# A change to a kernel

A Trainium2 kernel in raw Bass. Each change is traced through the code before it is run; then its result is given, and at the end why.

## The inputs

From the reference program:

~~~python
kernel_name = 'mk_adaln_attn_ffn_d2_seqx_r8_dee0a3'
~~~

The reference program's inputs, by name, type and shape:

~~~text
x: float32 [32, 32, 512]
cond_512: float32 [32, 64]
L0_cond_weights: float32 [4, 32, 32, 3]
L0_cond_biases: float32 [4, 32]
L0_cond_mod_w: float32 [4, 32, 64]
L0_cond_mod_b: float32 [4, 32]
L0_attn_Wqkv: float32 [6144, 512]
L0_attn_Wo: float32 [512, 4096]
L0_cond2_weights: float32 [4, 32, 32, 3]
L0_cond2_biases: float32 [4, 32]
L0_cond2_mod_w: float32 [4, 32, 64]
L0_cond2_mod_b: float32 [4, 32]
L0_ffn_weight: float32 [512, 512]
L0_ffn_lora_A: float32 [8, 512, 16]
L0_ffn_lora_B: float32 [8, 16, 512]
L0_ffn_gw1: float32 [32, 512]
L0_ffn_gb1: float32 [32]
L0_ffn_ln_gamma: float32 [32]
L0_ffn_ln_beta: float32 [32]
L0_ffn_gw2: float32 [8, 32]
L0_ffn_gb2: float32 [8]
L1_cond_weights: float32 [4, 32, 32, 3]
L1_cond_biases: float32 [4, 32]
L1_cond_mod_w: float32 [4, 32, 64]
L1_cond_mod_b: float32 [4, 32]
L1_attn_wq_a: float32 [128, 512]
L1_attn_q_a_ln_w: float32 [128]
L1_attn_wq_b: float32 [4096, 128]
L1_attn_wkv_a: float32 [96, 512]
L1_attn_kv_a_ln_w: float32 [32]
L1_attn_wkv_b: float32 [6144, 32]
L1_attn_wo: float32 [512, 4096]
L1_cond2_weights: float32 [4, 32, 32, 3]
L1_cond2_biases: float32 [4, 32]
L1_cond2_mod_w: float32 [4, 32, 64]
L1_cond2_mod_b: float32 [4, 32]
L1_ffn_W_base: float32 [512, 512]
L1_ffn_b_base: float32 [512]
L1_ffn_W_router: float32 [8, 512]
L1_ffn_A: float32 [8, 16, 512]
L1_ffn_B: float32 [8, 512, 16]
~~~

## The kernel

This version passes the check below. Parts that the changes do not touch are left out, as marked.

~~~python
import math
from contextlib import ExitStack
import numpy as np
import concourse.bass as bass
from concourse import mybir
F32 = mybir.dt.float32
F32R = mybir.dt.float32r
ACT = mybir.ActivationFunctionType
ALU = mybir.AluOpType
AX = mybir.AxisListType
B, C, L = 32, 32, 512
P = 128
# ... lines 13 to 20 left out
NET, LAYER, TAPS = 4, 4, 3
STYLE = 64
CONV_SCALE = 1.0 / float(np.sqrt(C * TAPS ** 2))
# ... lines 24 to 45 left out
NBLKS = NFWD + len(FIRST_ROWS)
# ... lines 47 to 55 left out
def placements():
# ... lines 57 to 60 left out
    for base, count, at_row, at_col in ((ADJ_D1, 4, 0, -3), (ADJ_D2, 4, 4, 0), (ADJ_D1C2, 2, 4, -1), (ADJ_D2C1, 2, 0, 0)):
        for r in range(R):
            pos = [3 - (at_row - r) + 2 * (at_col + j) for j in range(count)]
            js = [j for j in range(count) if 0 <= pos[j] < 6]
# ... lines 65 to 101 left out
NE, RANK, TOPK = 8, 16, 2
# ... lines 103 to 107 left out
QA, LAT, ROT, NOPE, VD = 128, 32, 64, 64, 128
# ... lines 109 to 111 left out
def yarn_tables():
    dim, base, factor, orig_max = ROT, 10000.0, 128.0, 1024
# ... lines 114 to 121 left out
    inv = extra / factor * (1.0 - keep) + extra * keep
# ... lines 123 to 130 left out
class Chain:
    def __init__(self, eng, sem):
        self.eng, self.sem, self.n = eng, sem, 0
    def mark(self, ins):
        self.n = self.n + 1
        ins.then_inc(self.sem, 1)
    def wait(self):
        self.eng.wait_ge(self.sem, self.n)
    def link(self, ins):
        self.mark(ins)
        self.wait()
def build(nc, a, out):
    ctx = ExitStack()
    with ctx:
# ... lines 145 to 152 left out
        def sem(name):
            return ctx.enter_context(nc.semaphore(name))
        ps = ctx.enter_context(nc.psum_tensor("ps", [P, 8, 512], F32))
# ... lines 156 to 158 left out
        in_scale = sb("in_scale", [P, NET, B])
        mid_scale = sb("mid_scale", [P, NET, LAYER, B])
# ... lines 161 to 230 left out
        ones = sb("ones", [P, P])
# ... lines 232 to 241 left out
        factor = flat_at(w_l0, 7168 + NET * LAYER * TAPS * C, TAPS, NBLKS)
# ... lines 243 to 317 left out
        count = ffn.take(2, 2 * NE)
# ... lines 319 to 351 left out
        q1_odd = beside.take(GQ, TOK)
        flat = beside.take(2, 16, C)
        q_lat = beside.take(GQ, TOK)
        q1 = [att1.take(GQ, TOK), q1_odd]
        qa_hi = rounded("qa_hi", [P, TOK], "arena", QA_AT)
        qa_lo = rounded("qa_lo", [P, TOK], "w_l0", 8 * TOK)
        wql_hi = rounded("wql_hi", [P, 2, GQ, 4 * LAT], "arena", WQL_AT)
        wql_lo = rounded("wql_lo", [P, 2, GQ, 4 * LAT], "xt", 3 * TOK)
        wq_hi = rounded("wq_hi", [P, NH // GQ, GQ * 2 * ROT], "w_l0", sp0.at)
        wq_lo = rounded("wq_lo", [P, NH // GQ, GQ * 2 * ROT], "arena", 0)
        kernel_parts[3][2] = q1_odd.rearrange("p g n -> p (g n)")
        stage1 = acts[:, 0:R * WPART]
        assert R * WPART + GQ * R * P <= NACT
        rows_dram = nc.dram_tensor("kernel_rows", (NET, KERNEL_ROWS, C, SPAN), F32).ap()
        edge_dram = nc.dram_tensor("edge_tokens", (2, 2, R * TOK), F32).ap()
        level_dram = nc.dram_tensor("level_rows", (2, NET * B, C), F32).ap()
        att1b = Region()
        att1b.at = att1.at - GQ * TOK
        wo1 = [att1b.take(GQ, R * P), att1b.take(GQ, R * P), wo1_last]
        probs1_t = fresh[:, :, :, :].rearrange("p b r c -> p (b r c)").rearrange(
            "p (a g j q) -> p a g j q", a=NTILE, g=GQ, j=G)
        made = fresh[:, :, :, :].rearrange("p b r c -> p (b r c)")
        w_nope = made[:, 0:2048].rearrange("p (a b) -> p a b", a=16)
        w_kb = made[:, 2048:3072].rearrange("p (a b) -> p a b", a=16)
        w_v = made[:, 3072:4096].rearrange("p (a b) -> p a b", a=NH)
        APPLY = (4, 5, 0)
        EDGE = (6, 7), (2, 3)
        COMPOSE = 6
        TURN = [6, 7]
        HEADS = 4
        HEADS1 = (5, 0)
# ... lines 383 to 388 stand in the diff
        s_style = sem("style_product_done")
        s_sq = sem("squared_scales_ready")
        s_demod = sem("demod_sums_done")
        s_sqrt = sem("demod_roots_ready")
        s_scales = sem("scales_ready")
        s_wblk = [sem(f"net{n}_edge_blocks_ready") for n in range(NET)]
        s_wrep = [sem("net0_replicated_taps_loaded"), sem("replicated_taps_loaded")]
        s_fscale = sem("first_row_scales_ready")
        s_hzero = sem("kernel_zeros_made")
        s_wst0 = [sem(f"l0_first_weights{r}_loaded") for r in range(R)]
        s_wturn = sem("turned_taps_ready")
        s_up = sem("upsampling_taps_ready")
        s_adj = sem("adjoint_blocks_placed")
        s_firsts = sem("first_blocks_ready")
        s_gen0 = sem("net0_first_rows_ready")
        s_gen = sem("first_rows_ready")
        s_cmp = sem("kernel_tile_done")
        s_cev = sem("kernel_tile_scaled")
        s_est = [sem(f"net{n}_kernel_rows_stored") for n in range(NET)]
        s_kern = [sem(f"net{n}_kernel_loaded") for n in range(NET)]
        s_level = sem("level_product_done")
        s_levelc = sem("level_step_ready")
        s_lturned = sem("levels_turned")
        s_lstore = sem("levels_stored")
        s_e0 = sem("edge_inputs_ready")
        s_ep = sem("edge_product_done")
        s_ev = sem("edge_values_ready")
        s_eout = sem("edge_outputs_copied")
        s_edram = sem("edge_outputs_kept")
        s_esplit = sem("edge_outputs_split")
        s_apply = sem("applied_group_done")
# ... lines 420 to 424 left out
        dve_steps = sem("dve_steps")
# ... lines 426 to 517 left out
        def ring_tile(name, left, count):
            ring_at[name] = len(ring_left) % 3
            ring_left.append((left, count))
# ... lines 521 to 541 left out
        def ring1_tile(name, left, count):
            ring1_at[name] = (1, 2, 6, 7)[len(ring1_left) % 4]
            ring1_left.append((left, count))
# ... lines 545 to 550 left out
                for n in range(8):
                    ring1_tile(("l", 1, n), s1_lat, 8 + n + 1)
            for k in range(8 if i + 2 < 8 else 0):
                ring1_tile(("q", i + 2, k), s1_rot, 8 * (i + 2) + k + 1)
        def latent(i):
            return xt[:, i, :] if i < R else late[:, i - R, :]
        def heads_of(j, low=False):
            h = (h_lo if low else h_hi).rearrange("d g (m j q) -> d m g j q", m=4, j=G)
            return h[:, :, :, j, :], ps[:, HEADS + j, :].rearrange("d (m g q) -> d m g q", m=4, g=GQ)
        def conv_blocks(eng, ch, tmp, net, layer, ready):
            n, b = NBLK[layer], BLK0[layer]
            acc = wblk[:, (net + 1) % NET, b:b + n, :]
            t = tmp[:, 0:n * C].rearrange("p (n c) -> p n c", c=C)
            for k in range(TAPS):
                w = wrep[:, net * LAYER + layer, k, :].unsqueeze(1).broadcast_to([P, n, C])
                f = factor[:, k, b:b + n].unsqueeze(2).broadcast_to([P, n, C])
                ch.link(eng.tensor_tensor(acc if k == 0 else t, w, f, ALU.mult))
                if k:
                    last = eng.tensor_tensor(acc, acc, t, ALU.add)
                    if k < TAPS - 1:
                        ch.link(last)
            last.then_inc(ready, 1)
        def first_half_rows(eng, net, h, ready):
            for chunk in range(2):
                dst = first_rows[:, net % 2, chunk, h * HALF:(h + 1) * HALF].rearrange("p (b o) -> p b o", o=C)
                last = eng.tensor_tensor(dst, firsts[:, net, chunk, :].unsqueeze(1).broadcast_to([P, HB, C]),
                                         mid_scale[:, net, 2, h * HB:(h + 1) * HB].unsqueeze(2)
                                         .broadcast_to([P, HB, C]), ALU.mult)
            last.then_inc(ready, 1)
        @block.sync
        def _(sp):
# ... lines 582 to 588 stand in the diff
            sp.dma_start(ident[:, :], a["ident"]).then_inc(s_setup, 16)
            for i in range(NGROUP // 2):
                pair = slice(2 * i * G, 2 * (i + 1) * G)
                sp.dma_start(stream[:, pair, 1:T + 1], a["x"][:, pair, :]).then_inc(s_stream[i], 16)
            sp.dma_start(rope0[:, :, :], a["rope0"]).then_inc(s_const_loaded, 16)
            sp.dma_start(causal[:, :], a["causal"]).then_inc(s_const_loaded, 16)
            sp.dma_start(rank_const[:, :], a["rank"]).then_inc(s_const_loaded, 16)
            def store_rows(net):
                big, mid = kern_e[net % 2], kern_mid[net % 2]
                sp.wait_ge(s_cev, NCMP * net + 12)
                sp.dma_start(rows_dram[net, 8:12].rearrange("m c x -> (m c) x"), big[:, 0, :]).then_inc(s_est[net], 16)
                sp.dma_start(rows_dram[net, 3:7].rearrange("m c x -> (m c) x"), big[:, 1, :]).then_inc(s_est[net], 16)
                sp.wait_ge(s_cev, NCMP * net + 13)
                for h in range(2):
                    sp.dma_start(rows_dram[net, 7, :, h * HALF:(h + 1) * HALF], mid[h * C:(h + 1) * C, :])\
                        .then_inc(s_est[net], 16)
            def load_kernel(net, group):
                for pi in range(R):
                    r0, r1 = (pi if group == 0 else 0), (pi + 1 if group == 2 else R)
                    m = 3 + 4 * group - pi
                    dst = kernel_parts[net][group][pi * C:(pi + 1) * C, :].rearrange("c (m x) -> c m x", m=R)
                    sp.dma_start(dst[:, r0:r1, :], rows_dram[net, m + r0:m + r1].rearrange("m c x -> c m x"))\
                        .then_inc(s_kern[net], 16)
            def load_levels(net):
                src = level_dram[:, net * B:(net + 1) * B, :].rearrange("w b c -> w (b c)")
                sp.dma_start(levels[net], src.unsqueeze(0).broadcast_to([P, 2, SPAN])).then_inc(s_kern[net], 16)
            def load_first(r):
                sp.wait_ge(s_cmp, NCMP * (r + 1))
                sp.dma_start(stage1[:, r * WPART:(r + 1) * WPART], a["w_qkv"][0][:, r, :]).then_inc(s_wst0[r], 16)
            store_rows(0)
            sp.wait_ge(s_est[0], 64)
# ... lines 620 to 637 left out
            def keep_edges(net):
# ... lines 639 to 646 left out
                for side in range(2):
                    rows = slice(side * B, (side + 1) * B)
# ... lines 649 to 654 left out
            def patch(net):
                keep_edges(net)
                sp.wait_ge(s_edram, 160 + 32 * net)
                ends = slice(0, T, T - 1)
                for h in range(2):
                    toks = slice(h * HALF, (h + 1) * HALF)
# ... lines 661 to 688 left out
            for i in range(2):
                pair = slice(i * HB, (i + 1) * HB)
# ... lines 691 to 711 left out
            sp.dma_start(wq1[:, :, ROT:ROT + ROT // 2], a["a1_pe"][:, :, ROT // 2:ROT]).then_inc(s1_w, 16)
            sp.dma_start(wq1[:, :, ROT + ROT // 2:2 * ROT], a["a1_pe"][:, :, 0:ROT // 2]).then_inc(s1_w, 16)
            sp.dma_start(a1_ln[:, 0, :], a["a1_ln"]).then_inc(s1_w, 16)
            sp.dma_start(rope1r, a["rope1r"]).then_inc(s1_w, 16)
            sp.dma_start(rope1c, a["rope1c"]).then_inc(s1_w, 16)
            sp.wait_ge(s_back[1], NGROUP)
            sp.dma_start(w_nope, a["a1_nope"]).then_inc(s1_wm, 16)
            sp.dma_start(w_kb, a["a1_kb"]).then_inc(s1_wm, 16)
            sp.dma_start(w_v, a["a1_v"]).then_inc(s1_wm, 16)
            for i in range(2):
                sp.dma_start(wo1[i], a["a1_wo"][i]).then_inc(s1_wo[i], 16)
            patch(2)
            for i in range(2, 8):
                if i > 2:
                    sp.wait_ge(s1_wc, i - 2)
                sp.dma_start(wo1[i % 3], a["a1_wo"][i]).then_inc(s1_wo[i % 3], 16)
            sp.dma_start(f1_in, a["f1_in"]).then_inc(s_fw[1], 16)
            sp.dma_start(f1_out, a["f1_out"]).then_inc(s_fw[1], 16)
            sp.dma_start(f1_bias[:, 0, :], a["f1_bias"]).then_inc(s_fw[1], 16)
            sp.dma_start(f1_main, a["f1_main"]).then_inc(s_fw[1], 16)
            sp.wait_ge(s1_pv, 16)
            load_kernel(3, 1)
            sp.wait_ge(s_hzero, 6)
            load_kernel(3, 0)
            sp.wait_ge(s_hzero, 7)
            load_kernel(3, 2)
            load_levels(3)
            patch(3)
            for i in range(NGROUP // 2):
                pair = slice(2 * i * G, 2 * (i + 1) * G)
# ... lines 742 to 750 stand in the diff
                          start=True, stop=True).then_inc(s_style, 1)
            def demod(nets, bank):
                for net in nets:
# ... lines 754 to 761 stand in the diff
            def adjoint(net, first, count=4):
                return adj[:, net, first:first + count, :].rearrange("p n c -> p (n c)")
            tile_n = [0]
            def kernel_bank():
                k = tile_n[0]
                tile_n[0] = k + 1
                if k >= COMPOSE:
                    pe.wait_ge(s_cev, k - COMPOSE + 1)
                return ps[:, k % COMPOSE, :]
            def columns(h):
                return slice(h * HALF, (h + 1) * HALF)
            def kernel_third(net):
                pe.wait_ge(s_adj, 1 + 3 * min(net, 2))
                for h in range(2):
                    if net:
                        pe.wait_ge(s_gen, 2 * (net - 1) + h + 1)
                    else:
                        pe.wait_ge(s_gen0, h + 1)
                    for chunk, first in enumerate((ADJ_C1, ADJ_C2)):
                        pe.matmul(kernel_bank(), adjoint(net, first), first_rows[:, net % 2, chunk, columns(h)],
                                  start=True, stop=True).then_inc(s_cmp, 1)
            def kernel_second(net):
                pe.wait_ge(s_adj, 2 + 3 * min(net, 2))
                for h in range(2):
                    pe.wait_ge(s_cev, NCMP * net + 2 * h + 2)
                    c1, c2 = kern_c[:, 0, columns(h)], kern_c[:, 1, columns(h)]
                    d1, d2 = kernel_bank(), kernel_bank()
                    pe.matmul(d1, adjoint(net, ADJ_D1), c1, start=True, stop=True)
                    pe.matmul(d2, adjoint(net, ADJ_D2), c2, start=True, stop=True)
                    pe.matmul(d1[64:128], adjoint(net, ADJ_D1C2, 2), c2, **ADD).then_inc(s_cmp, 1)
                    pe.matmul(d2[0:64], adjoint(net, ADJ_D2C1, 2), c1, **ADD).then_inc(s_cmp, 1)
            def kernel_first(net):
                pe.wait_ge(s_adj, 3 + 3 * min(net, 2))
                for h in range(2):
                    pe.wait_ge(s_cev, NCMP * net + 4 + 2 * h + 2)
                    for chunk, first in enumerate((ADJ_E1, ADJ_E3)):
                        pe.matmul(kernel_bank(), adjoint(net, first), kern_d[:, chunk, columns(h)],
                                  start=True, stop=True).then_inc(s_cmp, 1)
                o = kernel_bank()
                for chunk, first in enumerate((ADJ_E2A, ADJ_E2B)):
                    for h in range(2):
                        last = pe.matmul(o[h * C:(h + 1) * C], adjoint(net, first, 1), kern_d[:, chunk, columns(h)],
                                         start=(chunk == 0), stop=(chunk == 1), skip_group_check=True)
                last.then_inc(s_cmp, 1)
# ... lines 806 to 812 left out
            def turn_levels():
                pe.wait_ge(s_setup, N_SETUP)
# ... lines 815 to 871 left out
            def turn_first(stage, half_ready, groups):
                for what, count in half_ready if groups[0] == 0 else ():
                    pe.wait_ge(what, count)
                for g in groups:
                    turn(stage, g)
            def conv(net, all_ready):
                turns = {1: (4, 5), 2: (6, 7)}
                for g in range(NGROUP):
                    for what, count in all_ready if g == 1 else ():
                        pe.wait_ge(what, count)
                    for t in turns.get(g, ()) if net else ():
                        turn(net - 1, t)
                    if g == 0:
                        pe.wait_ge(s_kern[net], 16 * 13)
                        if net == 0:
                            pe.wait_ge(s_cev, NCMP * NET)
                    if net:
                        pe.wait_ge(s_added[net - 1], g + 1)
                    elif g % 2 == 0:
                        pe.wait_ge(s_stream[g // 2], 16)
                    if net == 0:
                        apply(net, g)
                        if g == 0:
                            edge_layer(net, 3)
                        if g == 1:
                            edge_turn(net)
                        continue
                    if g in (3, 4):
                        edge_layer(net, 2 * (g - 3))
                        apply(net, g, range(2))
                        edge_layer(net, 2 * (g - 3) + 1)
                        apply(net, g, range(2, 4))
                        continue
                    if g == 5:
                        edge_turn(net)
                    apply(net, g)
                pe.wait_ge(s_scaled, 8 * net + 6)
            kernel_third(0)
            kernel_second(0)
            pe.wait_ge(s_sq, 2)
            demod(range(1, NET), 7)
# ... lines 913 to 926 stand in the diff
            kernel_second(3)
            edge_layer(0, 1)
            kernel_first(3)
            edge_layer(0, 2)
            def attention0():
                ring_n = [0]
                def ring(name):
                    n = ring_n[0]
                    ring_n[0] = n + 1
                    if n >= 3:
                        left, count = ring_left[n - 3]
                        pe.wait_ge(left, count)
                    return ring_at[name]
                def keys_queries(i, tiles):
                    for k in tiles:
                        bank = ring(("kq", i, k))
                        chunk, half = k % (1 + GQ), k // (1 + GQ)
                        cols = slice(chunk * HD, (chunk + 1) * HD)
                        for r in range(R):
                            if k == 0:
                                pe.wait_ge(s_wlo, R * part(i) + r + 1)
                            x_hi = xt_hi[:, r, half * HALF:(half + 1) * HALF]
                            x_lo = xt_lo[:, half * G:(half + 1) * G, r, :]
                            for n, (w, x) in enumerate(((w_hi, x_hi), (w_hi, x_lo), (w_lo, x_hi))):
                                last = pe.matmul(ps[:, bank, :], w[:, r, cols], x,
                                                 start=(r == 0 and n == 0), stop=(r == R - 1 and n == 2))
                        last.then_inc(s_qkv, 1)
                def values(i):
                    for v in range(4):
                        bank = ring(("v", i, v))
# ... lines 957 to 978 left out
                def pv(i, half):
# ... lines 980 to 987 left out
                    for q in range(4 * half, 4 * half + 4):
                        for j in range(G):
                            rows = slice(32 * j, 32 * j + 32)
# ... lines 991 to 1045 left out
            def ffn(n):
# ... lines 1047 to 1080 left out
                if n == 0:
                    pe.wait_ge(s_both, 1)
                    pe.matmul(ps[:, 2, 0:P], ones[:, :], both.rearrange("p m k e -> p (m k e)"),
# ... lines 1084 to 1097 left out
            def attention1():
# ... lines 1099 to 1149 left out
                def ring(name):
                    n = ring_n[0]
                    ring_n[0] = n + 1
                    if n >= 4:
                        left, count = ring1_left[n - 4]
                        pe.wait_ge(left, count)
# ... lines 1156 to 1161 left out
                def queries(i, tiles):
                    for k in tiles:
                        bank = ring(("q", i, k))
                        g, half = k // 2, k % 2
                        cols = slice(g * 2 * ROT, (g + 1) * 2 * ROT)
# ... lines 1167 to 1174 left out
                def scores(i):
                    rows = slice(32 * (i % 4), 32 * (i % 4) + 32)
# ... lines 1177 to 1252 left out
        def _(act):
# ... lines 1254 to 1256 left out
            act.wait_ge(s_const, 1)
            act.activation(warm, eps[:, 0:1], ACT.Sqrt)
            def roots(ns, bank):
                act.activation(dval[:, LAYER * ns.start:LAYER * ns.stop, :],
                               ps[:, bank, ns.start * P:ns.stop * P].rearrange("p (n b) -> p n b", b=B), ACT.Sqrt,
                               bias=eps[:, 0:1], scale=CONV_SCALE ** 2).then_inc(s_sqrt, 1)
            def place_taps(nets, table, source):
                for r, first, at, n in table:
                    rows = slice(r * C, (r + 1) * C)
# ... lines 1266 to 1273 left out
            roots(slice(0, 1), 4)
            for n, nets in enumerate((slice(0, 1), slice(1, 2), slice(2, NET))):
# ... lines 1276 to 1278 left out
                if n == 1:
                    act.wait_ge(s_demod, 2)
                    roots(slice(1, NET), 7)
# ... lines 1282 to 1383 left out
            def attention1():
# ... lines 1385 to 1438 left out
                def spread(i, t):
# ... lines 1440 to 1442 left out
                    for j in range(G):
                        q = slice(32 * j, 32 * j + 32)
# ... lines 1445 to 1483 left out
        def _(dve):
# ... lines 1485 to 1487 left out
            dve.memset(ones[:, :], 1.0)
            ch.link(dve.memset(ssq, 0.0))
            dve.memset(eps[:, :], CONV_EPS).then_inc(s_const, 1)
# ... lines 1491 to 1500 left out
            dve.tensor_tensor(wsum4.rearrange("i n (r o) -> i n r o", r=R), wsum.unsqueeze(2).broadcast_to(over_r),
                              wsq[:, :, 2, :].unsqueeze(2).broadcast_to(over_r), ALU.add)
            s4 = sval[:, :, :].rearrange("p (n l) b -> p n l b", l=LAYER)
            d4 = dval[:, :, :].rearrange("p (n l) b -> p n l b", l=LAYER)
            def styles(ns, bank):
                of = slice(LAYER * ns.start, LAYER * ns.stop)
                dve.wait_ge(s_style, min(ns.start, 1) + 1)
                ch.link(dve.transpose(sval[:, of].rearrange("p n b -> p (n b)"), ps[:, bank, ns.start * P:ns.stop * P]))
                ch.link(dve.tensor_tensor(sval[:, of], sval[:, of],
                                          modb[:, of].unsqueeze(2).broadcast_to([P, of.stop - of.start, B]), ALU.add))
                for layer in range(LAYER):
                    rows = slice(C * layer, C * layer + C)
                    last = dve.tensor_tensor(ssq[rows, ns, layer, :], s4[rows, ns, layer, :], s4[rows, ns, layer, :],
                                             ALU.mult)
                last.then_inc(s_sq, 1)
            def turn_taps(ns):
                of = slice(LAYER * ns.start, LAYER * ns.stop)
                dve.wait_ge(s_wrep[min(ns.start, 1)], 64)
                for k in range(TAPS):
                    dve.transpose(wturn.rearrange("p n l k c -> p (n l) k c")[:, of, TAPS - 1 - k, :], wrep[:, of, k, :])\
                        .then_inc(s_wturn, 1)
            def first_scales(ns):
                dve.wait_ge(s_sqrt, min(ns.start, 1) + 1)
                ch.link(dve.reciprocal(d4[:, ns, 2, :], d4[:, ns, 2, :]))
                last = dve.scalar_tensor_tensor(mid_scale[:, ns, 2, :], d4[:, ns, 2, :], CONV_SCALE, s4[:, ns, 3, :],
                                                ALU.mult, ALU.mult)
                if ns.start:
                    last.then_inc(s_fscale, 1)
                    return
                ch.link(last)
# ... lines 1531 to 1542 stand in the diff
                for h in range(2):
                    last = dve.tensor_copy(mid_in[h * C:(h + 1) * C, ns, :],
                                           in_scale[h * C:(h + 1) * C, ns, h * HB:(h + 1) * HB])
                ch.link(last)
            def layer_biases():
                nexts = (d4[:, :, 1, :], s4[:, :, 2, :], s4[:, :, 3, :])
                dve.wait_ge(s_setup, N_SETUP)
                ch.mark(dve.reciprocal(d4[:, :, 3, :], d4[:, :, 3, :]))
                ch.link(dve.tensor_scalar(cbias[:, :, 1], cbias[:, :, 1], 2.0, None, ALU.mult))
                dve.tensor_scalar(mid_scale[:, :, 3, :], d4[:, :, 3, :], CONV_SCALE, None, ALU.mult)
                for k in range(3):
                    ch.mark(dve.tensor_tensor(mid_bias[:, :, k, :], nexts[k],
                                              cbias[:, :, k].unsqueeze(2).broadcast_to([P, NET, B]), ALU.mult))
                ch.wait()
                dve.tensor_scalar(edge[:, :, :], mid_bias[:, :, 1, :], -0.125, None, ALU.mult).then_inc(s_scales, 1)
            def tap_sums():
                taps = wrep.rearrange("p (n l) k c -> p n l k c", l=LAYER)[0:C, :, 1:4]
                ch.link(dve.tensor_tensor(wsum_f[0:C], taps[:, :, :, 0, :], taps[:, :, :, 1, :], ALU.add))
                dve.tensor_tensor(wsum_f[0:C], wsum_f[0:C], taps[:, :, :, 2, :], ALU.add).then_inc(s_levelc, 1)
            def scaled_tiles(net, tiles):
                tables = [(kern_c, mid_scale[:, net, 1, :])] * 4 + [(kern_d, mid_scale[:, net, 0, :])] * 4 \
                    + [(kern_e[net % 2], in_scale[:, net, :])] * 4
                for t in tiles:
                    k = NCMP * net + t
                    dve.wait_ge(s_cmp, k + 1)
                    if t == 8 and net >= 2:
                        dve.wait_ge(s_est[net - 2], 64)
                    bank = ps[:, k % COMPOSE, :].rearrange("p (b o) -> p b o", o=C)
                    if t < 12:
                        dst, scale = tables[t]
                        chunk, h = t % 2, t // 2 % 2
                        dst = dst[:, chunk, h * HALF:(h + 1) * HALF].rearrange("p (b o) -> p b o", o=C)
                        scale = scale[:, h * HB:(h + 1) * HB].unsqueeze(2).broadcast_to([P, HB, C])
                    else:
                        bank = bank[0:2 * C]
                        dst = kern_mid[net % 2].rearrange("p (b o) -> p b o", o=C)
                        scale = mid_in[:, net, :].unsqueeze(2).broadcast_to([2 * C, HB, C])
                    dve.tensor_tensor(dst, bank, scale, ALU.mult).then_inc(s_cev, 1)
            def level_step(n):
                dve.wait_ge(s_level, n + 1)
                out = level[0:C, n]
                ch.link(dve.tensor_tensor(out, ps[0:C, 6, 0:NET * B].rearrange("p (n b) -> p n b", b=B),
                                          mid_scale[0:C, :, n + 1, :], ALU.mult))
                if n == 2:
                    dve.tensor_copy(level[0:C, 3], mid_scale[0:C, :, 3, :])
                bias = mid_bias[0:C, :, n + 1, :] if n < 2 else cbias[0:C, :, 3].unsqueeze(2).broadcast_to([C, NET, B])
# ... lines 1589 to 1615 stand in the diff
                    dve.wait_ge(s_kern[net], 16 * 13)
                if g >= 2:
                    dve.wait_ge(s_tok, 8 * net + g - 1)
                shape = [P, G, R, C]
                src = ps[:, APPLY[g % 3], :].rearrange("t (b r c) -> t b r c", b=G, r=R)
                factor_of = levels[net][:, 0, g * P:(g + 1) * P].rearrange("t (b c) -> t b c", c=C)
                dve.tensor_tensor(half_done[net][:, g % 2, :].rearrange("t (b r c) -> t b r c", b=G, r=R), src,
                                  factor_of.unsqueeze(2).broadcast_to(shape), ALU.mult).then_inc(s_scaled, 1)
            def split_group(g):
                dve.wait_ge(s_thi, g + 1)
                x = half_done[0][:, 2 + g % 2, :].rearrange("t (b r c) -> t b r c", b=G, r=R)
                dve.tensor_tensor(tokens_lo(g), x, tokens_hi(g).bitcast(F32), ALU.subtract).then_inc(s_tlo, 1)
            def edge_values(net, layer):
                dve.wait_ge(s_ep, 5 * net + layer + 1)
                shape = [P, 2, B, 2]
                if layer == 3:
                    for side in range(2):
                        src = ps[:, EDGE[net > 0][0], 0:P].rearrange("p (s b t) -> p s b t", s=2, t=2)[:, side, :, side]
                        ch.mark(dve.tensor_tensor(e4[:, side, :], src, mid_scale[:, net, 3, :], ALU.mult))
                    ch.wait()
                    dve.tensor_scalar(e4, e4, cbias[:, net, 3:4], None, ALU.add).then_inc(s_ev, 1)
                    return
                dsts = ([e1], [e2[:, 0], e2[:, 1]], [e3[:, 0], e3[:, 1]])[layer]
                scale = mid_scale[:, net, layer, :].unsqueeze(1).unsqueeze(3).broadcast_to(shape)
                bias = mid_bias[:, net, layer, :].unsqueeze(1).unsqueeze(3).broadcast_to(shape)
                for n, dst in enumerate(dsts):
                    src = ps[:, EDGE[net > 0][n], 0:P].rearrange("p (s b t) -> p s b t", s=2, t=2)
                    ch.mark(dve.tensor_tensor(dst[:, :, :, 1:3], src, scale, ALU.mult))
                ch.wait()
                for dst in dsts:
                    last = dve.tensor_tensor(dst[:, :, :, 1:3], dst[:, :, :, 1:3], bias, ALU.add)
                if layer == 1:
                    ch.link(last)
                    for end, rows in ((e2[0:32, 0, 0, :, 1], slice(0, 32)), (e2[96:128, 1, 1, :, 2], slice(96, 128))):
# ... lines 1650 to 1656 left out
            def conv(net):
                if net == 0:
                    for layer in range(3):
                        scaled_tiles(3, (range(4), range(4, 8), range(8, 13))[layer])
# ... lines 1661 to 1692 left out
            def attention0():
                cos = rope0[:, 0, :]
                sin = rope0[:, 1, :]
                def rotate(i, k):
# ... lines 1697 to 1703 left out
                    for h in range(2):
                        src, dst = slice(64 * h, 64 * h + 64), slice(64 - 64 * h, 128 - 64 * h)
# ... lines 1706 to 1708 left out
                def split_heads(i, half):
                    for j in range(G):
                        dve.wait_ge(s_hhi, 8 * i + 4 * half + j + 1)
                        high, made = heads_of(j)
                        low, _ = heads_of(j, True)
# ... lines 1714 to 1798 left out
            def gate0():
# ... lines 1800 to 1833 left out
                ch.link(dve.tensor_reduce(count[:, 0, :], ps[:, 2, 0:P].rearrange("p (m k) -> p k m", m=NTILE),
                                          AX.X, ALU.add))
                ch.link(dve.tensor_scalar(count[:, 1, :], count[:, 0, :], float(CAPACITY), LORA0, ALU.is_le, ALU.mult))
                for n, g in ((0, 5), (1, 6)):
                    hot = both[:, :, n, :]
                    ch.link(dve.tensor_tensor(hot, hot, per_tile(count[:, 1, n * NE:(n + 1) * NE]), ALU.mult))
# ... lines 1840 to 1878 left out
            def attention1():
# ... lines 1880 to 1890 left out
                ch.wait()
                for dst, x, y in zip(parts, (pe1, pe2, pe2, pe1), (cos, sin, cos, sin)):
                    ch.mark(dve.tensor_tensor(dst, x, y, ALU.mult))
                ch.wait()
# ... lines 1895 to 1909 left out
                for q in range(2):
                    dve.wait_ge(s1_turnc, q + 1)
                    cols = slice(q * HALF, (q + 1) * HALF)
# ... lines 1913 to 1968 left out
        def _(pool):
# ... lines 1970 to 1973 left out
            def first_taps(ns):
                shape = [P, ns.stop - ns.start, 2, C]
                pool.wait_ge(s_wrep[min(ns.start, 1)], 64)
                for k in range(TAPS):
                    w = wrep.rearrange("p (n l) k c -> p n l k c", l=LAYER)[:, ns, 3, k, :].unsqueeze(2).broadcast_to(shape)
                    f = factor[:, k, NFWD:].unsqueeze(1).unsqueeze(3).broadcast_to(shape)
                    ch.link(pool.tensor_tensor(first_tmp[:, ns] if k else firsts[:, ns], w, f, ALU.mult))
                    if k:
                        last = pool.tensor_tensor(firsts[:, ns], firsts[:, ns], first_tmp[:, ns], ALU.add)
# ... lines 1983 to 1985 left out
            def upsampled(n, ns):
                shape = [P, ns.stop - ns.start, 2, C]
                pool.wait_ge(s_wturn, 3 * n + 3)
                for m, blend in enumerate(BLEND):
                    ch.mark(pool.tensor_scalar(up_tmp[:, m, ns], wturn[:, ns, 1].rearrange("p n k c -> p n (k c)"),
                                               2 * blend, None, ALU.mult))
                ch.wait()
                for k in range(TAPS):
                    for m, j in enumerate((slice(k, k + 4, 3), slice(k + 1, k + 3))):
                        w = up_tmp[:, m, ns, k * C:(k + 1) * C].unsqueeze(2).broadcast_to(shape)
                        last = pool.tensor_tensor(upw[:, ns, j, :], upw[:, ns, j, :], w, ALU.add)
                        if k < TAPS - 1:
                            ch.mark(last)
                    if k < TAPS - 1:
                        ch.wait()
                last.then_inc(s_up, 1)
# ... lines 2002 to 2012 left out
            def edge_inputs(net):
# ... lines 2014 to 2018 left out
                for side, at in ((0, 1), (1, T - 1)):
                    last = pool.tensor_tensor(e0[:, side, :, 1:3], stream[:, :, at:at + 2],
                                              in_scale[:, net, :].unsqueeze(2).broadcast_to([P, B, 2]), ALU.mult)
                last.then_inc(s_e0, 1)
            def tokens(net, g):
                pool.wait_ge(s_scaled, 8 * net + g + 1)
                if net == 0 and g >= 2:
                    pool.wait_ge(s_thi, g - 1)
                    pool.wait_ge(s_tlo, g - 1)
                x = half_done[net][:, g % 2, :].rearrange("t (b r c) -> t b r c", b=G, r=R)
                bias = levels[net][:, 1, g * P:(g + 1) * P].rearrange("t (b c) -> t b c", c=C)\
                    .unsqueeze(2).broadcast_to([P, G, R, C])
                dst = tokens_of(g) if net else half_done[0][:, 2 + g % 2, :].rearrange("t (b r c) -> t b r c", b=G, r=R)
                pool.tensor_tensor(dst, x, bias, ALU.add).then_inc(s_tok, 1)
            def first_half(net):
                pool.wait_ge(s_fscale, 1)
                if net >= 2:
                    pool.wait_ge(s_cmp, NCMP * (net - 2) + 4)
                for h in range(2):
                    first_half_rows(pool, net, h, s_gen)
            def conv(net):
                if net in (1, 3):
                    if net == 1:
                        pool.wait_ge(s_proj, 8 * NKV)
                    pool.memset(e_all[:, :, 0:1], 0.0)
                    pool.memset(e_all[:, :, 3:4], 0.0)
                for g in range(NGROUP):
                    if net and g == 2:
                        edge_inputs(net)
                    tokens(net, g)
                    if net == 0 and g < R:
                        if g == 0:
                            pool.wait_ge(s_est[2], 64)
# ... lines 2052 to 2064 stand in the diff
            for layer in range(2):
                edge_blocks(0, layer)
            first_half(3)
            for layer in range(2, LAYER):
                edge_blocks(0, layer)
            pool.wait_ge(s_scales, 1)
            edge_inputs(0)
            def soft_mask(i, n0, probs):
                for t in range(2):
                    pool.wait_ge(s_pull, n0 + 2 * i + t + 1)
                    pool.tensor_tensor(probs[:, t], probs[:, t], causal[:, :].unsqueeze(1)
                                       .broadcast_to([P, 16, C]), ALU.add).then_inc(s_masked, 1)
            def soft_shift(i, n0, probs, stat, tiles=(0, 1)):
                for t in tiles:
                    pool.wait_ge(s_max, n0 + 2 * i + t + 1)
                    pool.tensor_tensor(probs[:, t], probs[:, t], stat[:, t, 0, :].unsqueeze(2)
                                       .broadcast_to([P, 16, C]), ALU.subtract).then_inc(s_shift, 1)
            def soft_scale(i, n0, probs, stat):
                for t in range(2):
                    pool.wait_ge(s_recip, n0 + 2 * i + t + 1)
                    pool.tensor_tensor(probs[:, t], probs[:, t], stat[:, t, 1, :].unsqueeze(2)
                                       .broadcast_to([P, 16, C]), ALU.mult).then_inc(s_prob, 1)
            def attention1():
                pool.wait_ge(s1_wcc, 8)
                pool.wait_ge(s1_wqc, 2)
                pool.memset(made, 0.0).then_inc(s1_zero, 1)
                pool.wait_ge(s1_zero, 1)
                def split_queries(i):
                    pool.wait_ge(s1_whi, i + 1)
                    pool.tensor_tensor(wq_lo[:, i, :], wq1[:, GQ * i:GQ * (i + 1), :].rearrange("p h n -> p (h n)"),
                                       wq_hi[:, i, :].bitcast(F32), ALU.subtract).then_inc(s1_wlo, 1)
# ... lines 2096 to 2162 left out
def lay_out(inp):
# ... lines 2164 to 2217 left out
    a["factor"] = tap_factors().reshape(P, TAPS, NBLKS)
# ... lines 2219 to 2236 left out
~~~

## The check

Each version is built for the chip and then run in the instruction-level simulator with its race detector on. The run must end, and the outputs must be finite and agree with the reference within bounds. A version can fail by a data race, a semaphore race, a deadlock, NaN or inf, wrong values, a read of memory that it has not written, or a refusal by the build. The simulator fills memory that was never written with NaN and refuses most reads of bytes that still belong to an earlier tile.

## Change 1, to the kernel above

~~~diff
--- before.py
+++ after.py
@@ -383,6 +383,7 @@
         OUT1 = (6, 7, 4, 3, 1, 2, 5, 0)
         s_mod = sem("modulation_loaded")
         s_taps = sem("taps_loaded")
+        s_factor = sem("tap_factors_loaded")
         s_setup = sem("setup_loaded")
         s_stream = [sem(f"stream_pair{i}_loaded") for i in range(NGROUP // 2)]
         s_const = sem("constants_made")
@@ -582,7 +583,7 @@
             sp.dma_start(style, a["style"]).then_inc(s_mod, 16)
             sp.dma_start(modw[:, :, :], a["modw"]).then_inc(s_mod, 16)
             sp.dma_start(modb[:, :], a["modb"]).then_inc(s_mod, 16)
-            sp.dma_start(factor[:, :, :], a["factor"]).then_inc(s_setup, 16)
+            sp.dma_start(factor[:, :, :], a["factor"]).then_inc(s_factor, 16)
             for r in range(R):
                 sp.dma_start(wrep[r * C:(r + 1) * C, LAYER:, :, :], a["wrep"][:, LAYER:]).then_inc(s_wrep[1], 16)
             sp.dma_start(cbias[:, :, :], a["cbias"]).then_inc(s_setup, 16)
@@ -742,9 +743,14 @@
                 sp.wait_ge(s_added[3], 2 * i + 2)
                 sp.dma_start(out[:, pair, :], stream[:, pair, 1:T + 1]).then_inc(s_out, 16)
             sp.wait_ge(s_out, 16 * (NGROUP // 2))
-        N_SETUP = 16 * 3
+        N_SETUP = 16 * 2
         @block.tensor
         def _(pe):
+            def keep_clock(count):
+                for _ in range(count):
+                    pe.matmul(ps[:, COMPOSE - 1, 0:P], ones[:, :], ones[:, :], start=True, stop=True)
+            pe.wait_ge(s_const, 1)
+            keep_clock(8)
             pe.wait_ge(s_mod, 48)
             for nets, cols in ((slice(0, LAYER), slice(0, P)), (slice(LAYER, NET * LAYER), slice(P, NET * P))):
                 pe.matmul(ps[:, 6 if cols.start == 0 else 7, cols], style, modw[:, nets, :].rearrange("p n c -> p (n c)"),
@@ -754,8 +760,10 @@
                     last = pe.matmul(ps[:, bank, net * P:(net + 1) * P], wsum4[:, net, :],
                                      ssq[:, net, :, :].rearrange("p l b -> p (l b)"), start=True, stop=True)
                 last.then_inc(s_demod, 1)
+            keep_clock(4)
             pe.wait_ge(s_sq, 1)
             demod((0,), 4)
+            keep_clock(10)
             def blk(net, layer, first, count=4):
                 b = BLK0[layer] + first
                 return wblk[:, (net + 1) % NET, b:b + count, :].rearrange("p n c -> p (n c)")
@@ -913,14 +921,14 @@
             kernel_first(0)
             kernel_third(1)
             kernel_second(1)
+            kernel_first(1)
             level_step(0)
-            kernel_first(1)
+            kernel_third(2)
             level_step(1)
-            kernel_third(2)
+            kernel_second(2)
             level_step(2)
-            kernel_second(2)
+            kernel_first(2)
             turn_levels()
-            kernel_first(2)
             kernel_third(3)
             pe.wait_ge(s_lturned, 1)
             edge_layer(0, 0)
@@ -1531,12 +1539,13 @@
                 dve.wait_ge(s_firsts, 1)
                 for h in range(2):
                     first_half_rows(dve, 0, h, s_gen0)
+            def second_scales(ns):
+                ch.mark(dve.tensor_copy(in_scale[:, ns, :], s4[:, ns, 0, :]))
+                ch.mark(dve.scalar_tensor_tensor(mid_scale[:, ns, 1, :], s4[:, ns, 1, :], CONV_SCALE, s4[:, ns, 2, :],
+                                                 ALU.mult, ALU.mult))
             def tile_scales(ns):
-                dve.tensor_copy(in_scale[:, ns, :], s4[:, ns, 0, :])
                 for layer in range(2):
                     last = dve.reciprocal(d4[:, ns, layer, :], d4[:, ns, layer, :])
-                dve.scalar_tensor_tensor(mid_scale[:, ns, 1, :], s4[:, ns, 1, :], CONV_SCALE, s4[:, ns, 2, :],
-                                         ALU.mult, ALU.mult)
                 ch.link(last)
                 ch.link(dve.scalar_tensor_tensor(mid_scale[:, ns, 0, :], d4[:, ns, 0, :], CONV_SCALE, d4[:, ns, 1, :],
                                                  ALU.mult, ALU.mult))
@@ -1589,27 +1598,31 @@
                 dve.tensor_tensor(out, out, bias, ALU.add).then_inc(s_levelc, 1)
             styles(slice(0, 1), 6)
             turn_taps(slice(0, 1))
+            second_scales(slice(0, 1))
             first_scales(slice(0, 1))
+            scaled_tiles(0, range(4))
             tile_scales(slice(0, 1))
             turn_taps(slice(1, 2))
-            scaled_tiles(0, range(4))
+            scaled_tiles(0, range(4, 6))
             styles(slice(1, NET), 7)
-            scaled_tiles(0, range(4, 6))
+            scaled_tiles(0, range(6, 8))
             turn_taps(slice(2, NET))
-            scaled_tiles(0, range(6, 8))
             first_scales(slice(1, NET))
             scaled_tiles(0, range(8, 13))
+            second_scales(slice(1, NET))
+            scaled_tiles(1, range(4))
             tile_scales(slice(1, NET))
-            scaled_tiles(1, range(4))
+            scaled_tiles(1, range(4, 8))
             layer_biases()
+            scaled_tiles(1, range(8, 11))
             tap_sums()
-            scaled_tiles(1, range(4, 8))
+            scaled_tiles(1, range(11, 13))
             level_step(0)
-            scaled_tiles(1, range(8, 13))
+            scaled_tiles(2, range(4))
             level_step(1)
-            scaled_tiles(2, range(4))
+            scaled_tiles(2, range(4, 8))
             level_step(2)
-            scaled_tiles(2, range(4, 13))
+            scaled_tiles(2, range(8, 13))
             def scale_group(net, g):
                 dve.wait_ge(s_apply, 8 * net + g + 1)
                 if g == 0:
@@ -2052,13 +2065,13 @@
                         split_qkv(0, (g,))
             def edge_blocks(net, layer):
                 conv_blocks(pool, ch, tmpw, net, layer, s_wblk[net])
-            pool.wait_ge(s_setup, N_SETUP)
+            pool.wait_ge(s_factor, 16)
             first_taps(slice(0, 1))
             upsampled(0, slice(0, 1))
             first_taps(slice(1, NET))
-            upsampled(1, slice(1, 2))
             kernel_zeros(0, 0)
             kernel_zeros(0, 2)
+            upsampled(1, slice(1, 2))
             first_half(1)
             upsampled(2, slice(2, NET))
             first_half(2)
~~~

### Trace

1. The diff, hunk by hunk.
- Hunk 1: new semaphore `s_factor`.
- Hunk 2: the `factor` DMA increments `s_factor` instead of `s_setup`.
- Hunk 3: `N_SETUP` drops from 48 to 32. New `keep_clock` writes `ps[:, 5, 0:128]` (`COMPOSE - 1` = 5) from `ones`. PE waits on `s_const`, then runs `keep_clock(8)`.
- Hunk 4: `keep_clock(4)` before `demod((0,), 4)`, `keep_clock(10)` after.
- Hunk 5: PE `level_step(0..2)` and `turn_levels` each move behind one more kernel stage.
- Hunk 6: `second_scales` takes the writes of `in_scale` and `mid_scale[:, ns, 1]` out of `tile_scales`, with `ch.mark`.
- Hunk 7: the DVE call order changes.
- Hunk 8: Pool waits on `s_factor`; `upsampled(1)` moves behind `kernel_zeros`.

2. `s_setup` count. The printed increments are now `cbias` and `ident`: 2 × 16 = 32 = `N_SETUP`. Before, three gave 48. Waits in `turn_levels` and `layer_biases` ask for the full 32, so both loads have landed. `s_factor` has one DMA and a wait for 16.

3. What did Pool lose with the `s_setup` wait? Ordering after `cbias` and `ident`. The printed Pool code reads neither. `factor` is read in `first_taps` and `conv_blocks(pool, ...)`, both behind `pool.wait_ge(s_factor, 16)`. `edge_inputs` sits behind `s_scales`, posted inside `layer_biases` after `dve.wait_ge(s_setup, N_SETUP)`. Pool lines 1970-1973 and 2002-2012 are left out.

4. Is `ones` written before `keep_clock(8)` reads it? DVE runs:
`dve.memset(ones[:, :], 1.0)`, then `ch.link(dve.memset(ssq, 0.0))`, then `dve.memset(eps...).then_inc(s_const, 1)`.
The Trainium skill, "PSUM — Partial Sum Buffer", says the VectorE queue is strict FIFO and an increment attached to an engine instruction fires on completion. `link` puts a wait on the `ssq` memset's completion between `ones` and `eps`, so the increment comes two instructions and one wait after the `ones` write. `pe.wait_ge(s_const, 1)` closes it. This is the only printed increment of `s_const`.

5. `keep_clock` operands. Both inputs are SBUF `[128, 128]`; the output is 128 fp32 columns in one bank, with `start=True`. Bank 5's next writer is `kernel_bank()` at k = 5 (`d2` of `kernel_second(0)`, h = 0), on PE. The Trainium skill, "TensorE: Matmul & The Clock Gate", states that matmuls start and end in program order. The first printed reader of bank 5 is DVE at k = 5, behind `s_cmp >= 6`. Styles use banks 6 and 7, and `demod((0,), 4)` uses bank 4, so nobody else touches bank 5 during the 22 matmuls.

6. `second_scales(0)`: reads. `s4` is `sval`, written by the linked transpose and linked add in `styles(0)`. Ordered. For nets 1-3, `styles(slice(1, NET), 7)` still precedes `second_scales(slice(1, NET))`.

7. `second_scales(0)`: readers of its writes. Is `mid_scale[:, 0, 1]` complete before `scaled_tiles(0, range(4))` reads it? The two marks raise `ch.n` by 2. `first_scales(0)` follows with `ch.link(dve.reciprocal(...))`, whose wait is for the total `n`. That count is reached only when both marked instructions have finished. Closed for net 0, and for `in_scale[:, 0]`.

8. `second_scales(slice(1, NET))`. The new order:
`scaled_tiles(0, range(8, 13))`, `second_scales(slice(1, NET))`, `scaled_tiles(1, range(4))`.
The last instruction of `second_scales` is
`ch.mark(dve.scalar_tensor_tensor(mid_scale[:, ns, 1, :], ...))`,
which writes layer 1 of nets 1, 2, 3. `mark` only does `ins.then_inc(self.sem, 1)` and has no wait.
The next code is `scaled_tiles(1, ...)`, t = 0. Tile count per net is 13 (4 + 4 + 4 + 1, `range(8, 13)`), so k = 13. It runs `dve.wait_ge(s_cmp, 14)`, then `dve.tensor_tensor(dst, bank, scale, ALU.mult)` with `scale = mid_scale[:, 1, 1, 0:HB]`, the bytes just written.

9. Can `s_cmp >= 14` imply that write? `s_cmp` 14 comes from the first matmul of `kernel_third(1)`. Its waits:
- `s_adj >= 4`, from ACT.
- `s_gen >= 1`, from Pool `first_half(1)`, which depends on `s_fscale` from `first_scales(slice(1, NET))`. That call precedes `second_scales` on DVE.
- `s_cev >= 13 - 6 + 1 = 8`, DVE tile 7 of net 0, also earlier.
None depends on the marked write, which signals only `dve_steps`. The first wait on `dve_steps` after it is `ch.link(last)` in `tile_scales(slice(1, NET))`, which now stands after tiles 0-3 of net 1. In the old order that link stood between the write and the read.
The Trainium skill, "VectorE: DVE Perf Modes", warns that the drain after a DVE op does not make a same-engine read-after-write safe: without a semaphore the next op was measured reading stale data. Here the reader is the very next datapath instruction, with only a sequencer wait on an unrelated semaphore between. The pair is an unordered write and read of SBUF, present on every schedule that reaches it.

10. Remaining DVE reads. `mid_scale[:, 0, 0]` (tiles 4-7) is linked in `tile_scales(0)`, which precedes `range(4, 6)`. `in_scale` for nets 1-3 is first read by the `mid_in` copies, after the link of step 9's end. Tiles 4-7 of net 1 follow `tile_scales(slice(1, NET))`. `tile_scales(0)` reads `d4` behind `s_sqrt >= 1` in `first_scales(0)`.

11. Does anything hang before step 8's read?
- Tiles 0-3 of net 0 need `kernel_third(0)`: `s_gen0` from `first_scales(0)`, and `s_adj >= 1`. ACT's waits are left out; `turn_taps(1)` now comes later, and net 0's first adjoints would come from net 0 taps.
- Tiles 4-5 now precede `styles(1..)`. `kernel_second(0)` needs `s_cev` 2 and 4 and precedes `pe.wait_ge(s_sq, 2)`. No cycle.
- Tiles 6-7 come from the same `kernel_second(0)`.
- `first_scales(1..)` needs `s_sqrt >= 2`: `demod(range(1, NET), 7)` after `styles(1..)`, both earlier.
- Tiles 8-12 need `kernel_first(0)`: `s_cev` 6 and 8, `s_adj >= 3`.
- Pool's `upsampled(1)` needs `s_wturn >= 6`, posted after `tile_scales(0)`. `kernel_zeros` is left out.
The printed waits let the run reach k = 13.

12. Later order, briefly. PE `kernel_first(1)` allocates k = 21 to 25, waiting on `s_cev` 16 to 20 plus 19 and 21; DVE gives 21 after tiles 4-7 of net 1. DVE then does `layer_biases`, tiles 8-10, `tap_sums`, tiles 11-12, then `level_step(0)`, which waits on `s_level >= 1`. PE issues its `level_step(0)` after `kernel_first(1)`. The same interleave holds for steps 1 and 2 on both engines: third(2), level 1, second(2), level 2, first(2). PE's `level_step` body is left out.

13. Weighing. The semaphore counts close (steps 2-3), `keep_clock` closes (steps 4-5), and no cycle shows in the printed waits. One fault remains: the write of `mid_scale[:, 1:4, 1, :]` and its read by net 1's tile 0 have no wait between them, on every schedule. With the race detector on, the run is forecast to stop there with a data race.

Verdict before the run: it fails with a data race (chance of passing: 8 in 100).

### Result

The version failed with a data race.

~~~text
RaceCondition: Single-core race (core 0)
READ(mid_scale) without proper synchronization with prior op WRITE(mid_scale) which is DVE instruction #63, but this READ is only synchronized with DVE instructions through #56.
Prior Instruction I-6520 : DVE TensorScalarPtr out=[dt.float32@mid_scale_set+160:[[512, 128], [128, 3], [1, 32]]] in=[dt.float32@arena_set+4768:[[18496, 128], [128, 3], [1, 32]], 0.05892556509887897, dt.float32@arena_set+4800:[[18496, 128], [128, 3], [1, 32]]] op0=AluOpType.mult reverse0=False op1=AluOpType.mult reverse1=False apply_transpose=False is_tensor_scalar_addr=False is_scalar_tensor_tensor=True is_tensor_tensor_scan=False negate_second_output=False  update:S[dve_steps]++1
Current Instruction I-6522 : DVE TensorTensor wait:S[kernel_tile_done]>=14 out=[dt.float32@w_l0_set:[[9216, 128], [1, 512]]] in=[dt.float32@ps_set+512:[[4096, 128], [1, 512]], dt.float32@mid_scale_set+160:[[512, 128], [1, 16], [0, 32]]] op=AluOpType.mult  update:S[kernel_tile_scaled]++1
~~~

## Trying a fix

Steps 8 and 9 of the trace found this fault. I-6520, DVE instruction #63, is the marked write of `mid_scale[:, ns, 1, :]` in `second_scales(slice(1, NET))`; I-6522 is net 1's tile 0, whose `kernel_tile_done` >= 14 leaves DVE synchronized only through #56.

~~~diff
--- before.py
+++ after.py
@@ -1542,5 +1542,5 @@
             def second_scales(ns):
                 ch.mark(dve.tensor_copy(in_scale[:, ns, :], s4[:, ns, 0, :]))
-                ch.mark(dve.scalar_tensor_tensor(mid_scale[:, ns, 1, :], s4[:, ns, 1, :], CONV_SCALE, s4[:, ns, 2, :],
+                ch.link(dve.scalar_tensor_tensor(mid_scale[:, ns, 1, :], s4[:, ns, 1, :], CONV_SCALE, s4[:, ns, 2, :],
                                                  ALU.mult, ALU.mult))
             def tile_scales(ns):
~~~

`link` keeps the increment and adds a wait for the full `dve_steps` count, so both writes of `second_scales` finish before tile 0 reads. The count stays the same, and the wait concerns only earlier DVE instructions, so it closes no cycle. The remaining risk is a second fault hidden behind this one: the later `level_step` and `turn_levels` order, or a left-out reader of `factor` that relied on `s_setup`. The printed waits there close, so passing is likely. Chance of passing: 85 in 100.

The patched version passed the check.

The run confirms the cure in the simulator; the patched version was not run on a chip. The new wait puts both writes of `second_scales(slice(1, NET))` before net 1's tile 0. At the net 0 call it is redundant, since the link in `first_scales` already covers those writes. The rest of the change stays. No other printed place needs mending. `keep_clock` and the new call order passed with the patch, but no run tested them alone.

## Why change 1 failed

A DVE read of bytes that an earlier DVE instruction wrote needs a wait that takes in that write, or an explicit drain between the two; their order in the queue alone is not enough, as step 9 says. Before the change, the link on the `mid_scale[:, ns, 0, :]` instruction in `tile_scales`, issued after the write, protected the read. The change moved the write into `second_scales` and put `scaled_tiles(1, range(4))` ahead of that link.

On the chip no wait holds the read back once `s_cmp` has reached its count; whether the elements would then be read stale was not run.

The trace in hindsight. Steps 8 and 9 decided it: they found the mark without a wait and showed that PE's waits do not depend on the write. For `s_adj` the ACT lines are left out, and the message, with its limit at #56, bears the step out. Step 9's "that link stood between the write and the read" holds for position, but `ch.link(last)` was attached to the reciprocal issued before the write; the second link covered the write.

Steps 3, 11 and 12 rested on left-out Pool, ACT and PE `level_step` lines, and step 11 guessed the source of net 0's adjoints. The failing run reached k = 13, and the patched version passed with those hunks unchanged, which settles the doubts about hangs and order, and `keep_clock`, for the simulator. The source of those adjoints stays unprinted.

To carry over. When a write moves into a helper that uses `mark` without a wait, or calls on one engine are reordered, check every call site for a wait on that engine's own semaphore between the write and its first reader. Its count must take in the write, or a later compute instruction in that engine's in-order queue. A wait on another engine's semaphore counts only if that increment depends on the write.
